# A change to a kernel

A Trainium2 kernel in raw Bass. Each change is traced through the code before it is run; then its result is given, and at the end why.

## The inputs

From the reference program:

~~~python
kernel_name = 'mk_gnn_preln_d2_gnn_r8_997d68'
~~~

The reference program's inputs, by name, type and shape:

~~~text
x: float32 [6250, 128]
src: int32 [100000]
dst: int32 [100000]
edge_attr_128: float32 [100000, 128]
L0_gnn_W1: float32 [2, 128, 128]
L0_gnn_b1: float32 [2, 128]
L0_gnn_gamma: float32 [2, 128]
L0_gnn_beta: float32 [2, 128]
L0_gnn_W2: float32 [2, 128, 128]
L0_gnn_b2: float32 [2, 128]
L1_gnn_w1a: float32 [128, 128]
L1_gnn_b1a: float32 [128]
L1_gnn_w1b: float32 [128, 128]
L1_gnn_b1b: float32 [128]
L1_gnn_eps1: float32 []
L1_gnn_w2a: float32 [128, 128]
L1_gnn_b2a: float32 [128]
L1_gnn_w2b: float32 [128, 128]
L1_gnn_b2b: float32 [128]
L1_gnn_eps2: float32 []
~~~

## The kernel

This version passes the check below. Parts that the changes do not touch are left out, as marked.

~~~python
from contextlib import ExitStack
from itertools import accumulate, groupby
from math import sqrt
import concourse.bass as bass
from concourse import mybir
ALU = mybir.AluOpType
ACT = mybir.ActivationFunctionType
AX_X = mybir.AxisListType.X
F32 = mybir.dt.float32
I32 = mybir.dt.int32
I16 = mybir.dt.int16
F16 = mybir.dt.float16
BF16 = mybir.dt.bfloat16
P = 128
NODES = 6250
EDGES = 100000
D = 128
EPP = 4
SUP = P * EPP
SUPERS = -(-EDGES // SUP)
TAIL_START = EDGES - SUP
OVERLAP = SUPERS * SUP - EDGES
SLOTS = 4
# ... lines 24 to 28 left out
BLOCKS = -(-NODES // P)
PADDED = BLOCKS * P
ACC = PADDED + WIN
GB = 4
GROUPS = -(-BLOCKS // GB)
# ... lines 34 to 38 left out
CHUNKS = COUNTED * EPP
# ... lines 40 to 68 left out
RING = 3
# ... lines 70 to 72 left out
RAW_CHUNKS = SLOTS * EPP
# ... lines 74 to 77 left out
    layer, k = divmod(n, TURNS)
# ... lines 79 to 89 left out
SPLIT = [(0, 13), (13, 25), (25, 37), (37, BLOCKS)]
HALF_B = SPLIT[1][1]
PARTS = 3
LN_EPS = 1e-5
BN_EPS = 1e-5
LAYERS = 4
assert SUPERS % SLOTS == 0 and OVERLAP % EPP == 0 and SECOND <= P
assert FIRST <= COUNTED < SUPERS and UNITS == KEPT and KEPT_TURNS % 2 == 1 and SKIP % 2 == 0
assert CB % 2 == 0 and IOTA <= 1024 and MOST_CHUNKS <= CELL_RING and EPP * D == 512
assert CBANKS == 4 and UPG * CW <= 512 and HALF_B * UPG >= CELL_RING * BLOCKS // 2
def group_blocks(g):
    return range(g * GB, min((g + 1) * GB, BLOCKS))
def group_cols(g):
    return g * GB * P, len(group_blocks(g)) * P
# ... lines 104 to 106 left out
def gnn_kernel(nc, x, src, dst, edge_attr, W1, b1, gamma, beta, W2, b2,
               w1a, b1a, w1b, b1b, eps1, w2a, b2a, w2b, b2b, eps2, out):
    with ExitStack() as ctx:
        ctx.enter_context(nc.allow_non_contiguous_dma(reason="columns of biases"))
        def sb(name, shape, dt=F32):
            return ctx.enter_context(nc.sbuf_tensor(name, shape, dt))
        def sem(name):
            return ctx.enter_context(nc.semaphore(name))
        count_store = nc.dram_tensor("count_store", [KEPT, P, CB], F16, kind="Internal").ap()
        table = nc.dram_tensor("node_table", [PADDED, D], F32, kind="Internal").ap()
        ident = sb("ident", [P, P])
        iota_c = sb("iota_c", [P, IOTA], I16)
        round_off = sb("round_off", [P, BLOCKS])
        ones_row = sb("ones_row", [1, P])
        w_first = sb("w_first", [P, LAYERS, D])
        w_second = sb("w_second", [P, LAYERS, D])
# ... lines 123 to 126 left out
        bias_last = sb("bias_last", [P, D])
# ... lines 128 to 130 left out
        hid = sb("hid", [P, PADDED])
        raw = hid[:, 0:4 * SUP].bitcast(I32).rearrange("p (t e) -> p t e", t=4)
        flt = hid[:, 4 * SUP:8 * SUP].rearrange("p (t e) -> p t e", t=4)
        src_c = hid[:, 8 * SUP:8 * SUP + CHUNKS].bitcast(I32).rearrange("p (s j) -> p s j", j=EPP)
        src_hi = hid[:, 8 * SUP + CHUNKS:8 * SUP + 2 * CHUNKS].bitcast(I32).rearrange("p (s j) -> p s j", j=EPP)
        cell_shift_f = hid[0:1, 8 * SUP + 2 * CHUNKS:8 * SUP + 3 * CHUNKS]
        RAW0 = 8 * SUP + 3 * CHUNKS + SUPERS
        raw_stats = hid[:, RAW0:RAW0 + 6 * RAW_CHUNKS].rearrange("p (c k) -> p c k", k=6)
        raw_tmp = hid[:, RAW0 + 6 * RAW_CHUNKS:RAW0 + 9 * RAW_CHUNKS].rearrange("p (k c) -> p k c", k=3)
# ... lines 140 to 145 stand in the diff
        loc_all = sb("loc_all", [P, SUPERS, EPP])
        base_f = hid[0:1, 8 * SUP + 3 * CHUNKS:8 * SUP + 3 * CHUNKS + SUPERS]
        pair_f = sb("pair_f", [1, PAIRED])
        spare = hid[0:1, 0:4 * SUP]
        unit_f = spare[:, 0:3 * KEPT].rearrange("o (k s) -> o k s", k=3)
# ... lines 151 to 154 left out
        reached_f = spare[:, PAIRED:PAIRED + BLOCKS]
# ... lines 156 to 161 left out
        rows_x = sb("rows_x", [P, BLOCKS, D])
        rows_h = sb("rows_h", [P, BLOCKS, D])
        acc = sb("acc", [P, ACC])
        hid_rows = hid[:, :].rearrange("p (b d) -> p b d", d=D)
        ln_tmp = sb("ln_tmp", [P, 3, BLOCKS])
        ln_neg_mean = sb("ln_neg_mean", [P, BLOCKS])
        ln_var = sb("ln_var", [P, BLOCKS])
        ln_rstd = sb("ln_rstd", [P, BLOCKS])
        bn_stats = sb("bn_stats", [P, GROUPS, 6])
# ... lines 171 to 176 left out
        xg = sb("xg", [P, 2, SLOTS, EPP, D])
        first_i = sb("first_i", [1, 2, WINDOWS], I32)
        hot = hid[:, 0:2 * SLOTS * EPP * WIN].rearrange("p (q u j w) -> p q u j w", q=2, u=SLOTS, j=EPP)
        late_hot = rows_h[:, :, :].rearrange("p b d -> p (b d)")[:, 0:2 * SLOTS * EPP * WIN].rearrange(
            "p (q c w) -> p q c w", q=2, w=WIN)
        cell_room = sb("cell_room", [P, max(UPG * HALF_B * CW, CELL_RING * CB)], F16)
        cells = cell_room[:, 0:CELL_RING * CB].rearrange("p (r c) -> p r c", c=CB)
        counts = [cell_room[:, 0:UPG * HALF_B * CW].rearrange("p (s c) -> p s c", s=UPG),
                  hid[:, :].bitcast(F16)[:, 0:UPG * (BLOCKS - HALF_B) * CW].rearrange("p (s c) -> p s c", s=UPG)]
        product = sb("product", [P, UPG, CW])
        count_out = sb("count_out", [P, 2, CB], F16)
# ... lines 188 to 193 stand in the diff
        RING0 = LN0 + 5 * D
        ea = xp_room[:, RING0:RING0 + 2 * RING * SLOTS * EPP * D].bitcast(F32).rearrange(
            "p (t u j d) -> p t u j d", t=RING, u=SLOTS, j=EPP)
        psG = ctx.enter_context(nc.psum_tensor("psG", [P, 4, 512], F32))
        psA = ctx.enter_context(nc.psum_tensor("psA", [P, 4, 512], F32))
        iota_bank = psG[:, 2, :].bitcast(I16)
        ea_stage = psG[:, 3, 0:EPP * D]
        params_loaded = sem("params_loaded")
        x_loaded = [sem(f"x_loaded{g}") for g in range(GROUPS)]
# ... lines 203 to 232 left out
        bias_added = sem("bias_added")
        rows_ready = sem("rows_ready")
        table_written = sem("table_written")
        cols_turned = sem("cols_turned")
        cols_ready = sem("cols_ready")
        first_done = sem("first_done")
        hid_ready = sem("hid_ready")
        bn_var_ready = sem("bn_var_ready")
        bn_std_ready = sem("bn_std_ready")
# ... lines 242 to 247 stand in the diff
        resid_ready = sem("resid_ready")
        hi_ready = sem("hi_ready")
        rest_ready = sem("rest_ready")
        mid_ready = sem("mid_ready")
# ... lines 252 to 262 left out
        ea_loaded = [sem(f"ea_loaded{t}") for t in range(RING)]
# ... lines 264 to 280 left out
        reduced = [sem(f"reduced{q}") for q in range(2)]
        added = sem("added")
        counts_used = [sem(f"counts_used{h}") for h in range(2)]
        products_out = sem("products_out")
# ... lines 285 to 291 stand in the diff
        CHUNK_ROWS = ((0, FIRST), (1, COUNTED - FIRST))
        STAT_COLS = ((0, 0, 0, 3, 2, 0), (1, 0, 3, 1, 0, 256), (2, 1, 0, 1, 1, 256), (3, 1, 1, 3, 3, 0))
        CHUNK_COLS = (((0, 0), (3, 400)), ((2, 0), (3, 432)))
        def load_rounds(eng):
            eng.wait_ge(rounds_ready, 1)
            return eng.value_load(plan_i[0:1, 0:1], min_val=1, max_val=BLOCKS)
# ... lines 298 to 312 left out
        def _(sp):
            def load_indices(arr, k, loaded):
                half = FIRST * SUP
                sp.dma_start(raw[:, k, :], arr[0:half].rearrange("(s e) -> s e", e=SUP)).then_inc(loaded, 16)
                sp.dma_start(raw[0:SECOND - 1, k + 1, :],
                             arr[half:half + (SECOND - 1) * SUP].rearrange("(s e) -> s e", e=SUP)).then_inc(loaded, 16)
                sp.dma_start(raw[SECOND - 1:SECOND, k + 1, :],
                             arr[TAIL_START:EDGES].rearrange("(s e) -> s e", s=1)).then_inc(loaded, 16)
            load_indices(src, 0, src_loaded)
            sp.wait_ge(pad_cleared, 1)
            for g in range(GROUPS):
                b0, nb = g * GB, len(group_blocks(g))
                if g < GROUPS - 1:
                    sp.dma_start(rows_x[:, b0:b0 + nb, :],
                                 x[b0 * P:(b0 + nb) * P, :].rearrange("(b p) d -> p b d", p=P)).then_inc(x_loaded[g], 16)
                else:
                    sp.dma_start(rows_x[0:LAST_BLOCK, b0, :], x[b0 * P:NODES, :]).then_inc(x_loaded[g], 16)
            load_indices(dst, 2, dst_loaded)
            for l in range(2):
                sp.dma_start(w_first[:, l, :], W1[l]).then_inc(params_loaded, 16)
                sp.dma_start(w_second[:, l, :], W2[l]).then_inc(params_loaded, 16)
                for dst_col, a in ((bias_first[:, l:l + 1], b1), (bias_second[:, l:l + 1], b2),
                                   (bn_gamma[:, l:l + 1], gamma), (bn_beta[:, l:l + 1], beta)):
                    sp.dma_start(dst_col, a[l:l + 1, :].rearrange("o d -> d o")).then_inc(params_loaded, 16)
            for k, a in enumerate((w1a, w1b, w2a, w2b)):
                sp.dma_start(w_rows[:, k, :], a).then_inc(params_loaded, 16)
# ... lines 339 to 344 stand in the diff
            def load_turn(n):
                k, t = n % TURNS, n % RING
                e0 = k * SLOTS * SUP
                most = SLOTS - 1
                sp.dma_start(ea[:, t, 0:most, :, :].rearrange("p u j d -> p u (j d)"),
# ... lines 350 to 352 left out
                sp.dma_start(ea[:, t, most, :, :].rearrange("p j d -> p (j d)"),
                             edge_attr[e1:e1 + SUP, :].rearrange("(p j) d -> p (j d)", j=EPP)
                             ).then_inc(ea_loaded[t], 16)
            def store_table(version):
                for g in range(GROUPS):
                    b0, nb = g * GB, len(group_blocks(g))
                    sp.wait_ge(rows_ready, version * LG + g + 1)
                    sp.dma_start(table_b[:, b0:b0 + nb, :], rows_h[:, b0:b0 + nb, :]).then_inc(table_written, 16)
            def edges(layer):
                for n in range(layer * TURNS, (layer + 1) * TURNS):
                    for k in units_in(turn_chunks(n)):
                        sp.wait_ge(count_evicted, k + 1)
                        sp.dma_start(count_store[k], count_out[:, k % 2, :]).then_inc(count_stored[k % 2], 16)
                    if n + RING < EDGE_TURNS:
                        sp.wait_ge(scattered[n % 2], sp.snap(rounds * (n // 2 + 1) + 1))
                        load_turn(n + RING)
            def load_half(layer, k, h):
                group = 0 if isinstance(k, int) else sp.snap(k * use).with_bounds(min_val=0, max_val=LEFT_PAIRS)
                n = sp.snap(k + groups_before(layer, pairs) + 1)
                b = (slice(0, HALF_B * CW), slice(HALF_B * CW, CB))[h]
                sp.wait_ge(counts_used[h], n)
                sp.dma_start(counts[h][:, :, :],
                             count_store[bass.DynSlice(group * UPG, UPG), :, b].rearrange("s p c -> p s c")
                             ).then_inc(counts_loaded[h], 16)
            def load_counts(layer):
                sp.wait_ge(parts_ready, (layer - 1) * NSPLIT)
                load_half(layer, 0, 1)
                with sp.Fori(0, pairs) as k:
# ... lines 381 to 384 left out
            for n in range(1, RING):
                load_turn(n)
            rounds = load_rounds(sp)
# ... lines 388 to 390 left out
            skipped, pairs, use = load_plan(sp)
            sp.wait_ge(cells_used, CHUNKS)
            for h in range(2):
                sp.wait_ge(count_stored[h], 16 * len(range(h, UNITS, 2)))
# ... lines 395 to 400 left out
            for g in range(GROUPS):
                b0, nb = g * GB, len(group_blocks(g))
                sp.wait_ge(rows_ready, LAYERS * LG + g + 1)
                if g < GROUPS - 1:
                    sp.dma_start(out[b0 * P:(b0 + nb) * P, :].rearrange("(b p) d -> p b d", p=P),
                                 rows_h[:, b0:b0 + nb, :]).then_inc(out_written, 16)
                else:
                    sp.dma_start(out[b0 * P:NODES, :], rows_h[0:LAST_BLOCK, b0, :]).then_inc(out_written, 16)
            sp.wait_ge(out_written, 16 * GROUPS)
        @block.gpsimd
        def _(pool):
            nc.gpsimd.memset(rows_x[:, BLOCKS - 1, :], 0.0).then_inc(pad_cleared, 1)
            nc.gpsimd.memset(acc[:, PADDED:ACC], 0.0).then_inc(consts_made, 1)
            nc.gpsimd.memset(small_eps[:, :], LN_EPS).then_inc(consts_made, 1)
            nc.gpsimd.memset(ident[:, :], 0.0).then_inc(consts_made, 1)
# ... lines 416 to 423 left out
            for layer in range(2):
                if layer == 1:
                    pool.wait_ge(table_written, 16 * GROUPS * 2)
                for n in range(layer * TURNS, (layer + 1) * TURNS):
                    if n == RAW_TURNS:
                        pool.wait_ge(table_written, 16 * GROUPS)
# ... lines 430 to 441 left out
            for layer in range(2, LAYERS):
                pool.wait_ge(table_written, 16 * GROUPS * (layer + 1))
# ... lines 444 to 459 left out
        def _(act):
# ... lines 461 to 466 left out
            def norm_rows(q, version):
                act.wait_ge(ln_var_ready, q + 1)
                act.activation(ln_rstd[:, :], ln_var[:, :], ACT.Sqrt, bias=small_eps[:, 0:1]).then_inc(ln_std_ready, 1)
                if version > 0:
                    act.wait_ge(table_written, 16 * LG * version)
# ... lines 472 to 490 left out
            def stage_attributes(i):
                n, u = divmod(i, SLOTS)
                if u == 0:
                    act.wait_ge(ea_loaded[n % RING], 32 * (n // RING + 1))
                act.copy(ea_stage, ea[:, n % RING, u, :, :].rearrange("p j d -> p (j d)")).then_inc(ea_staged, 1)
# ... lines 496 to 525 left out
            def counted_edges(layer):
# ... lines 527 to 532 left out
                def product_out(k, adds):
# ... lines 534 to 536 left out
                    act.copy(product[:, :, :], psA[:, 0, 0:UPG * CW].rearrange("p (s c) -> p s c", s=UPG)
# ... lines 538 to 544 left out
            def split_features(layer):
                for c in range(NSPLIT + 1):
                    if c < NSPLIT:
                        a, b = SPLIT[c]
                        act.wait_ge(rows_ready, (layer + 1) * LG)
                        act.activation(xp[:, a:b, 0, :], rows_h[:, a:b, :], ACT.Copy,
# ... lines 551 to 555 left out
            def hidden(layer, g):
                c0, w = group_cols(g)
                act.wait_ge(first_done, layer * LG + g + 1)
                bank = g % 4 if layer != 2 else g % 2
                act.activation(hid[:, c0:c0 + w], psG[:, bank, 0:w], ACT.Identity if layer < 2 else ACT.Relu,
                               bias=bias_first[:, layer:layer + 1]).then_inc(hid_ready, 1)
            def second_out(layer, g):
                c0, w = group_cols(g)
                act.wait_ge(second_done, layer * LG + g + 1)
                act.activation(acc[:, c0:c0 + w], psA[:, g % 4, 0:w], ACT.Relu,
                               bias=bias_second[:, layer:layer + 1]).then_inc(next_ready, 1)
# ... lines 567 to 575 stand in the diff
                if layer < 2:
                    for g in range(GROUPS):
                        hidden(layer, g)
                    act.wait_ge(bn_var_ready, layer + 1)
# ... lines 580 to 586 stand in the diff
                        act.activation(hid[:, c0:c0 + w], hid[:, c0:c0 + w], ACT.Relu, bias=bn_shift[:, 0:1],
                                       scale=bn_scale[:, 0:1]).then_inc(act_ready, 1)
# ... lines 589 to 595 stand in the diff
                c0, w = group_cols(g)
                act.wait_ge(cols_turned, g + 1)
                act.copy(acc[:, c0:c0 + w], psG[:, g % 4, 0:w]).then_inc(cols_ready, 1)
            centre_raw(0)
            act.wait_ge(weights_turned, 1)
            for k in range(4):
                dst_w = (w_first, w_second)[k % 2]
                act.copy(dst_w[:, 2 + k // 2, :], psG[:, 1, k * P:(k + 1) * P]).then_inc(weights_ready, 1)
            centre_raw(1)
            act.wait_ge(params_loaded, PARAMS)
# ... lines 606 to 619 left out
        def _(dve):
            steps = [0]
            def link(ins):
                steps[0] += 1
                ins.then_inc(vec, 1)
                dve.wait_ge(vec, steps[0])
# ... lines 626 to 630 left out
            def stats_of(g):
                for b in group_blocks(g):
                    last = nc.vector.bn_stats(ln_stats[:, b, :], rows_x[:, b, :])
                return last
            def norm_rows(q):
                mean = lambda k: ln_stats[:, :, 3 * k + 1]
                sq = lambda k: ln_stats[:, :, 3 * k + 2]
                nc.vector.tensor_tensor(ln_tmp[:, 0, :], mean(0), mean(1), ALU.add)
                nc.vector.tensor_tensor(ln_tmp[:, 1, :], mean(0), mean(1), ALU.subtract)
                link(nc.vector.tensor_tensor(ln_tmp[:, 2, :], sq(0), sq(1), ALU.add))
                nc.vector.tensor_scalar(ln_neg_mean[:, :], ln_tmp[:, 0, :], -0.5, None, ALU.mult)
                link(nc.vector.scalar_tensor_tensor(out=ln_var[:, :], in0=ln_tmp[:, 1, :], scalar=0.25,
                                                    in1=ln_tmp[:, 1, :], op0=ALU.mult, op1=ALU.mult))
                nc.vector.scalar_tensor_tensor(out=ln_var[:, :], in0=ln_tmp[:, 2, :], scalar=1.0 / D,
                                               in1=ln_var[:, :], op0=ALU.mult, op1=ALU.add).then_inc(ln_var_ready, 1)
                for g in range(CENTRED[q], GROUPS):
                    for b in group_blocks(g):
                        last = nc.vector.tensor_scalar(rows_h[:, b, :], rows_x[:, b, :], ln_neg_mean[:, b:b + 1], 0.0,
# ... lines 649 to 653 left out
                for g in range(GROUPS + LAG):
                    if g < GROUPS:
                        b0, nb = g * GB, len(group_blocks(g))
                        if g < CENTRED[q]:
                            dve.wait_ge(centred, q * CENTRED[0] + g + 1)
                        nc.vector.tensor_tensor(rows_h[:, b0:b0 + nb, :], rows_h[:, b0:b0 + nb, :],
                                                ln_rstd[:, b0:b0 + nb].unsqueeze(2).broadcast_to((P, nb, D)),
                                                ALU.mult).then_inc(rows_ready, 1)
                    if q == 1 and g >= LAG:
                        c0, w = group_cols(g - LAG)
                        dve.wait_ge(cols_turned, LG + g - LAG + 1)
                        nc.vector.tensor_scalar(acc[:, c0:c0 + w], psG[:, (g - LAG) % 4, 0:w], one_eps[:, 0:1], None,
                                                ALU.mult).then_inc(cols_ready, 1)
            def raw_statistics(n):
# ... lines 668 to 681 left out
                nc.vector.scalar_tensor_tensor(out=raw_var, in0=raw_tmp[:, 2, :], scalar=1.0 / D,
                                               in1=raw_var, op0=ALU.mult, op1=ALU.add).then_inc(raw_var_ready, 1)
# ... lines 684 to 703 left out
            def clear_windows(layer):
                if layer == 0:
                    dve.wait_ge(weights_ready, 4)
                dve.wait_ge(rows_ready, (layer + 1) * LG)
# ... lines 708 to 719 left out
            def windows_of(layer, n, r):
# ... lines 721 to 725 left out
                nc.vector.tensor_scalar(first_i[:, q, :], pair_f[:, pair0:pair0 + WINDOWS],
                                        round_off[0:1, bass.DynSlice(r, 1)], float(NODES),
                                        ALU.add, ALU.min).then_inc(firsts_set[q], 1)
                loc = loc_all[:, super0:super0 + SLOTS, :].rearrange("p s j -> p (s j)")
                nc.vector.scalar_tensor_tensor(
                    out=hot[:, q, :, :, :].rearrange("p u j w -> p (u j) w"),
                    in0=loc.unsqueeze(2).broadcast_to((P, SLOTS * EPP, WIN)),
                    scalar=round_off[:, bass.DynSlice(r, 1)],
                    in1=iota_bank[:, 0:WIN].unsqueeze(1).broadcast_to((P, SLOTS * EPP, WIN)),
                    op0=ALU.subtract, op1=ALU.is_equal).then_inc(hot_set[q], 1)
            def chunk_rows(n):
# ... lines 737 to 742 left out
                elif hots(n) > 2:
                    dve.wait_ge(cells_used, [c for t in range(n - RAW_TURNS) for c in turn_chunks(t)][-1] + 1)
                nc.vector.tensor_tensor(
                    src_hot[:, slot, 0:len(chunks), :],
                    iota_bank[:, 0:P].unsqueeze(1).broadcast_to((P, len(chunks), P)),
                    src_lo_all[:, chunks[0]:chunks[-1] + 1].unsqueeze(2).broadcast_to((P, len(chunks), P)),
                    ALU.is_equal).then_inc(src_hot_ready, 1)
            def chunk_cells(c):
                if c >= CELL_RING:
                    dve.wait_ge(cells_used, c - CELL_RING + 1)
                for h in range(2):
                    nc.vector.tensor_scalar(cells[:, c % CELL_RING, h * IOTA:(h + 1) * IOTA], iota_bank[:, 0:IOTA],
                                            float(h * IOTA), cell_all[:, c:c + 1], ALU.add, ALU.is_equal
                                            ).then_inc(cells_ready, 1)
            def slot_sum(n, u):
                dve.wait_ge(ea_staged, (n - RAW_TURNS) * SLOTS + u + 1)
                dve.wait_ge(gathered[n % 2][u], 16 * EPP * (n // 2 + 1))
                nc.vector.tensor_tensor(ea[:, n % RING, u, :, :].rearrange("p j d -> p (j d)"), ea_stage,
                                        xg[:, n % 2, u, :, :].rearrange("p j d -> p (j d)"),
# ... lines 762 to 767 stand in the diff
                        for c in slot_chunks(n, u):
# ... lines 769 to 774 stand in the diff
                        for u in range(SLOTS):
                            slot_sum(RAW_TURNS, u)
                end = (layer + 1) * TURNS
                for h, q in enumerate((end % 2, 1 - end % 2)):
# ... lines 779 to 788 left out
            def late_windows(layer, k, q):
# ... lines 790 to 793 left out
                with dve.Fori(0, rounds) as r:
                    add_late_windows(q, dve.snap(m + r), dve.snap(r * WINDOWS + a))
                    nc.vector.tensor_scalar(first_i[:, q, :], pair_f[:, bass.DynSlice(pair0, WINDOWS)],
                                            round_off[0:1, bass.DynSlice(r, 1)], float(NODES),
                                            ALU.add, ALU.min).then_inc(firsts_ready[q], 1)
                    loc = loc_all[:, bass.DynSlice(super0, SLOTS), :].rearrange("p s j -> p (s j)")
                    nc.vector.scalar_tensor_tensor(
                        out=late_hot[:, q, :, :], in0=loc.unsqueeze(2).broadcast_to((P, SLOTS * EPP, WIN)),
                        scalar=round_off[:, bass.DynSlice(r, 1)],
                        in1=iota_bank[:, 0:WIN].unsqueeze(1).broadcast_to((P, SLOTS * EPP, WIN)),
                        op0=ALU.subtract, op1=ALU.is_equal).then_inc(hot_ready[q], 1)
            def add_units(layer, k, adds):
# ... lines 806 to 809 left out
                for w, first in enumerate(firsts):
                    dve.wait_ge(added, dve.snap(adds + (w + 1)))
                    window_add(product[:, w, :], first, CW).then_inc(added, 1)
            def counted_edges(layer):
                dve.wait_ge(table_written, 16 * LG * (layer + 1))
# ... lines 815 to 829 left out
            def split_features(layer):
                for c in range(NSPLIT + 1):
                    if c < NSPLIT:
                        a, b = SPLIT[c]
                        dve.wait_ge(hi_ready, (layer - 2) * NSPLIT + c + 1)
                        nc.vector.scalar_tensor_tensor(out=hid_rows[:, a:b, :], in0=rows_h[:, a:b, :],
                                                       scalar=use_counts[:, 0:1], in1=xp[:, a:b, 0, :],
                                                       op0=ALU.mult, op1=ALU.subtract).then_inc(rest_ready, 1)
                    if c > 0:
                        a, b = SPLIT[c - 1]
# ... lines 840 to 845 stand in the diff
                        c0, _ = group_cols(g)
                        dve.wait_ge(hid_ready, layer * LG + g + 1)
                        last = nc.vector.bn_stats(bn_stats[:, g, :], hid[:, c0:c0 + real_cols(g)])
                    last.then_inc(bn_step, 1)
# ... lines 850 to 852 left out
                    nc.vector.reciprocal(bn_tmp[:, :], bn_std[:, :]).then_inc(bn_step, 1)
                    dve.wait_ge(bn_step, 4 * layer + 2)
                    nc.vector.tensor_tensor(bn_scale[:, :], bn_tmp[:, :], bn_gamma[:, layer:layer + 1], ALU.mult).then_inc(bn_step, 1)
                    dve.wait_ge(bn_step, 4 * layer + 3)
# ... lines 857 to 867 stand in the diff
                        if g > 0:
                            dve.wait_ge(resid_ready, g)
                            last = stats_of(g - 1)
                    link(last)
                elif layer == 3:
                    dve.wait_ge(table_written, 16 * LG * LAYERS)
                    dve.wait_ge(bias_added, 1)
                    for g in range(GROUPS):
                        b0, nb = g * GB, len(group_blocks(g))
                        dve.wait_ge(second_done, layer * LG + g + 1)
                        nc.vector.tensor_tensor(rows_h[:, b0:b0 + nb, :], rows_x[:, b0:b0 + nb, :],
# ... lines 879 to 899 stand in the diff
            for g in range(GROUPS):
                dve.wait_ge(x_loaded[g], 16)
                last = stats_of(g)
            link(last)
            norm_rows(0)
            dve.wait_ge(dst_loaded, 48)
            for h, rows in halves:
# ... lines 907 to 910 left out
                link(nc.vector.tensor_copy(f, raw[0:rows, 2 + h, :]))
                nc.vector.tensor_reduce(chunk[:, 0:EPP], by_chunk, AX_X, ALU.min)
                link(nc.vector.tensor_reduce(chunk[:, EPP:2 * EPP], by_chunk, AX_X, ALU.max))
                nc.vector.tensor_reduce(st[:, 0:1], chunk[:, 0:EPP], AX_X, ALU.min)
                link(nc.vector.tensor_reduce(st[:, 1:2], chunk[:, EPP:2 * EPP], AX_X, ALU.max))
                nc.vector.tensor_tensor(st[:, 2:3], st[:, 1:2], st[:, 0:1], ALU.subtract).then_inc(stat_ready, 1)
                nc.vector.tensor_scalar(f, f, st[:, 0:1], None, ALU.subtract).then_inc(loc_float, 1)
# ... lines 918 to 925 left out
            link(nc.vector.tensor_copy(base_f[:, :], psA[0:1, 0, 0:SUPERS]))
            pair = lambda t, k, n: t[:, 0:2 * n].rearrange("o (u k) -> o u k", k=2)[:, :, k]
            nc.vector.tensor_tensor(pair_f[:, :], pair(base_f, 0, PAIRED), pair(base_f, 1, PAIRED), ALU.min)
            link(nc.vector.tensor_tensor(last_f[:, :], base_f[:, :], psA[0:1, 1, 0:SUPERS], ALU.add))
            link(nc.vector.tensor_tensor(pair_last_f[:, :], pair(last_f, 0, PAIRED), pair(last_f, 1, PAIRED), ALU.max))
            for k in range(2):
                nc.vector.tensor_tensor(pair(shift_f, k, PAIRED), pair(base_f, k, PAIRED), pair_f[:, :],
                                        ALU.subtract).then_inc(shift_ready, 1)
            link(nc.vector.tensor_tensor(pair_last_f[:, :], pair_last_f[:, :], pair_f[:, :], ALU.subtract))
            link(nc.vector.tensor_reduce(plan_f[:, 0:1], pair_last_f[:, :], AX_X, ALU.max))
            dve.wait_ge(more_consts, 3)
            link(nc.vector.tensor_scalar(reached_f[:, :], round_off[0:1, :], plan_f[:, 0:1], None, ALU.is_le))
            link(nc.vector.tensor_reduce(plan_f[:, 1:2], reached_f[:, :], AX_X, ALU.add))
# ... lines 939 to 942 left out
            for k, m, j, nj, bank, at in STAT_COLS:
                nc.vector.tensor_copy(by_super[:, m, :, j:j + nj],
                                      psA[0:1, bank, at:at + nj * COUNTED].rearrange("o (j s) -> o s j", j=nj)
# ... lines 946 to 953 left out
            for k0, nk, c0, m in UNIT_RUNS:
                nc.vector.tensor_copy(cell_shift_f[:, c0:c0 + nk * m].rearrange("o (u c) -> o u c", c=m),
                                      unit_f[:, 0, k0:k0 + nk].unsqueeze(2).broadcast_to((1, nk, m))).then_inc(unit_step, 1)
            nc.vector.tensor_copy(unit_i[:, :], unit_f[:, 0, :])
            nc.vector.tensor_tensor(unit_f[:, 2, :], unit_f[:, 1, :], unit_f[:, 0, :], ALU.subtract).then_inc(unit_step, 1)
            dve.wait_ge(unit_step, len(STAT_COLS) + 3 * len(UNIT_RUNS) + 1)
            nc.vector.tensor_tensor(cell_shift_f.rearrange("o (s j) -> o s j", j=EPP),
                                    base_f[:, 0:COUNTED].unsqueeze(2).broadcast_to((1, COUNTED, EPP)),
                                    cell_shift_f.rearrange("o (s j) -> o s j", j=EPP), ALU.subtract).then_inc(cell_shift_ready, 1)
            link(nc.vector.tensor_reduce(plan_f[:, 2:3], unit_f[:, 2, :], AX_X, ALU.max))
# ... lines 964 to 966 left out
            nc.vector.tensor_scalar(plan_i[:, 1:2], plan_f[:, 3:4], float(SKIP), None, ALU.mult).then_inc(plan_ready, 1)
            nc.vector.tensor_scalar(plan_i[:, 2:3], plan_f[:, 3:4], -float(SKIP // 2), float(TURNS // 2), ALU.mult,
                                    ALU.add).then_inc(plan_ready, 1)
            raw_sums(1)
            dve.wait_ge(flag_turned, 1)
            nc.vector.tensor_copy(use_counts[:, :], psA[:, 2, 0:1]).then_inc(flag_ready, 1)
            dve.wait_ge(chunks_turned, 2)
            for h, rows in CHUNK_ROWS:
                bank, at = CHUNK_COLS[0][h]
                nc.vector.tensor_copy(src_c[:, h * FIRST:h * FIRST + rows, :].rearrange("p s j -> p j s"),
                                      psG[:, bank, at:at + EPP * rows].rearrange("p (j s) -> p j s", j=EPP)).then_inc(src_cells, 1)
# ... lines 978 to 982 left out
            for h, rows in CHUNK_ROWS:
                bank, at = CHUNK_COLS[1][h]
                part = slice(h * FIRST, h * FIRST + rows)
                nc.vector.scalar_tensor_tensor(
                    out=cell_all[:, :].rearrange("p (s j) -> p j s", j=EPP)[:, :, part],
                    in0=src_hi.rearrange("p s j -> p j s")[:, :, part], scalar=float(CW),
                    in1=psG[:, bank, at:at + EPP * rows].rearrange("p (j s) -> p j s", j=EPP),
                    op0=ALU.mult, op1=ALU.add).then_inc(src_cells, 1)
            dve.wait_ge(src_cells, 6)
            dve.wait_ge(cell_shift_turned, 2)
            for bank in range(2):
                part = slice(bank * 512, min(CHUNKS, (bank + 1) * 512))
                nc.vector.tensor_tensor(cell_all[:, part], cell_all[:, part], psA[:, bank, 0:part.stop - part.start],
                                        ALU.add).then_inc(src_cells, 1)
            dve.wait_ge(src_cells, 8)
            dve.wait_ge(shift_turned, 1)
            link(nc.vector.tensor_tensor(loc_all[:, :, :], loc_all[:, :, :],
                                         psG[:, 1, 0:SUPERS].unsqueeze(2).broadcast_to((P, SUPERS, EPP)), ALU.add))
            link(nc.vector.memset(loc_all[0:OVERLAP // EPP, SUPERS - 1, :], -1.0))
            dve.wait_ge(params_loaded, PARAMS)
            for k in range(2):
                link(nc.vector.tensor_scalar(one_eps[:, k:k + 1], eps_col[:, k:k + 1], 1.0, None, ALU.add))
# ... lines 1005 to 1009 left out
            dve.wait_ge(more_consts, 3)
            for layer in range(LAYERS):
                if layer in (0, 2):
                    dve.wait_ge(cols_ready, (layer // 2 + 1) * LG)
# ... lines 1014 to 1020 stand in the diff
                    edges(layer)
                else:
                    split_features(layer)
                    counted_edges(layer)
# ... lines 1025 to 1028 left out
        def _(pe):
# ... lines 1030 to 1035 left out
            def turn_indices(tables, ready, bank0, done):
                for h, rows in ((0, FIRST), (1, SECOND)):
                    pe.wait_ge(ready, h + 1)
                    for j in range(EPP):
                        last = nc.tensor.transpose(psG[:, bank0 + h, j * P:j * P + rows],
                                                   flt[0:rows, tables + h, j::EPP], ident[0:rows, 0:rows])
# ... lines 1042 to 1044 left out
            def turn_rows(q):
                for g in range(GROUPS):
                    pe.wait_ge(rows_ready, (0, 2)[q] * LG + g + 1)
                    if g >= 4:
                        pe.wait_ge(cols_ready, q * LG + g - 3)
                    for k, b in enumerate(group_blocks(g)):
                        last = nc.tensor.transpose(psG[:, g % 4, k * P:(k + 1) * P], rows_h[:, b, :], ident[:, :])
                    last.then_inc(cols_turned, 1)
            def build_counts(n):
                chunks = turn_chunks(n)
                for i, c in enumerate(chunks):
# ... lines 1056 to 1062 left out
                    for bank in range(CBANKS):
                        c0 = bank * 512
                        w = min(512, CB - c0)
                        last = nc.tensor.matmul(psA[:, bank, 0:w], src_hot[:, hots(n) % 2, i, :],
                                                cells[:, c % CELL_RING, c0:c0 + w], start=(c == first), stop=(c == end - 1))
                    last.then_inc(cells_used, 1)
            def edge_windows(layer, n):
                q, t = n % 2, n % RING
# ... lines 1071 to 1085 left out
            def multiply_counts(layer, k, h):
                out_cols = psA[:, 0, 0:UPG * CW].rearrange("p (s c) -> p s c", s=UPG)
# ... lines 1088 to 1092 left out
                blocks = (range(0, HALF_B), range(HALF_B, BLOCKS))[h]
                for i, b in enumerate(blocks):
                    for part in range(PARTS):
                        last = nc.tensor.matmul(out_cols, xp[:, b, part, :], counts[h][:, :, i * CW:(i + 1) * CW],
                                                start=(b == 0 and part == 0), stop=(b == BLOCKS - 1 and part == PARTS - 1))
                last.then_inc(counts_used[h], 1)
            def late_windows(layer, k, q):
# ... lines 1100 to 1102 left out
                with pe.Fori(0, rounds) as r:
                    pe.wait_ge(hot_ready[q], pe.snap(m + r))
                    for h, slots in enumerate(HALVES):
# ... lines 1106 to 1121 left out
            def mlp(layer):
                if layer < 2:
                    pe.wait_ge(window_added, pe.snap(rounds * ((layer + 1) * TURNS * WINDOWS) + ((layer + 1) * 2 * WINDOWS + 1)))
                    pe.wait_ge(count_evicted, LAYER_UNITS[layer])
                else:
                    pe.wait_ge(added, pe.snap(adds_before(layer + 1, pairs, rounds) + 1))
# ... lines 1128 to 1138 stand in the diff
                            first_product(layer, g, g % 2, 2)
                        if LAG <= g < GROUPS + LAG:
                            second_product(layer, g - LAG)
                        if g >= 2 * LAG:
                            to_rows(layer, g - 2 * LAG, 2 + g % 2, 2)
                else:
                    for g in range(GROUPS + LAG):
                        if g < GROUPS:
                            first_product(layer, g, g % 4, 4)
                        if g >= LAG:
                            last_product(layer, g - LAG)
            def first_product(layer, g, bank, banks):
                c0, w = group_cols(g)
                if g >= banks:
                    pe.wait_ge(hid_ready, layer * LG + g - banks + 1)
                nc.tensor.matmul(psG[:, bank, 0:w], w_first[:, layer, :], acc[:, c0:c0 + w],
                                 start=True, stop=True).then_inc(first_done, 1)
            def second_product(layer, g):
                c0, w = group_cols(g)
                pe.wait_ge(act_ready if layer < 2 else hid_ready, layer * LG + g + 1)
                if g >= 4:
# ... lines 1160 to 1165 stand in the diff
                    pe.wait_ge(rows_ready, LAYERS * LG + g - 3)
                for k, b in enumerate(group_blocks(g)):
                    last = nc.tensor.matmul(psA[:, g % 4, k * P:(k + 1) * P], hid[:, b * P:(b + 1) * P],
                                            w_second[:, layer, :], start=True, stop=True)
                last.then_inc(second_done, 1)
# ... lines 1171 to 1177 stand in the diff
                    last = nc.tensor.transpose(psG[:, bank, k * P:(k + 1) * P], acc[:, b * P:(b + 1) * P], ident[:, :])
                last.then_inc(rows_turned, 1)
            turn_rows(0)
            pe.wait_ge(params_loaded, PARAMS)
            pe.wait_ge(cols_ready, LG)
            for k in range(4):
                last = nc.tensor.transpose(psG[:, 1, k * P:(k + 1) * P], w_rows[:, k, :], ident[:, :])
# ... lines 1185 to 1187 left out
            for h, rows in ((0, FIRST), (1, SECOND)):
                for k, col in ((0, 0), (1, 2)):
                    last = nc.tensor.matmul(psA[0:1, k, h * FIRST:h * FIRST + rows], win_stat[0:rows, h, col:col + 1],
                                            ident[0:rows, 0:rows], start=(h == 0), stop=True, skip_group_check=True)
            for h, rows in CHUNK_ROWS:
                for k, m, j, nj, bank, at in STAT_COLS:
                    for i in range(nj):
                        c0 = at + i * COUNTED + h * FIRST
                        col = m * EPP + j + i
                        last = nc.tensor.matmul(psA[0:1, bank, c0:c0 + rows], chunk_stat[0:rows, h, col:col + 1],
                                                ident[0:rows, 0:rows], start=(h == 0), stop=True, skip_group_check=True)
# ... lines 1199 to 1205 left out
            for k in range(2):
                for h, rows in CHUNK_ROWS:
                    bank, at = CHUNK_COLS[k][h]
                    for j in range(EPP):
                        last = nc.tensor.transpose(psG[:, bank, at + j * rows:at + (j + 1) * rows],
                                                   flt[0:rows, 2 * k + h, j * P:(j + 1) * P], ident[0:rows, 0:rows])
                last.then_inc(chunks_turned, 1)
            pe.wait_ge(cell_shift_ready, 1)
            for bank in range(2):
                part = slice(bank * 512, min(CHUNKS, (bank + 1) * 512))
                nc.tensor.matmul(psA[:, bank, 0:part.stop - part.start], ones_row[0:1, :], cell_shift_f[0:1, part],
                                 start=True, stop=True).then_inc(cell_shift_turned, 1)
            pe.wait_ge(flag_ready, 1)
            nc.tensor.matmul(psA[:, 2, 0:1], ones_row[0:1, :], plan_f[0:1, 3:4], start=True, stop=True).then_inc(flag_turned, 1)
# ... lines 1220 to 1249 left out
~~~

## The check

Each version is built for the chip and then run in the instruction-level simulator with its race detector on. The run must end, and the outputs must be finite and agree with the reference within bounds. A version can fail by a data race, a semaphore race, a deadlock, NaN or inf, wrong values, a read of memory that it has not written, or a refusal by the build. The simulator fills memory that was never written with NaN and refuses most reads of bytes that still belong to an earlier tile. The race detector takes semaphore waits and drains, with what follows from them, as order. Queue order serves between TensorE's matmuls and transposes, except in the row-tile case below; on another engine it does not order a compute instruction's write after an earlier compute instruction's read, whatever the distance. It also counts as data races, when nothing orders them, two engines on one PSUM bank and 32-partition quadrant, reads included; two matmuls from different row tiles of one tiling mode into one bank and quadrant; and two Pool instructions in which different Q7 cores both read or both write the same 16 partitions, the cores being counted from each operand's start partition. A wait on an engine's compute instruction covers its earlier compute instructions. Most reads of SBUF or PSUM bytes last written under another tensor's name are refused, padding included.

## Change 1, to the kernel above

~~~diff
--- before.py
+++ after.py
@@ -140,6 +140,8 @@
         raw_neg_mean = hid[:, RAW0 + 9 * RAW_CHUNKS:RAW0 + 10 * RAW_CHUNKS]
         raw_var = hid[:, RAW0 + 10 * RAW_CHUNKS:RAW0 + 11 * RAW_CHUNKS]
         raw_rstd = hid[:, RAW0 + 11 * RAW_CHUNKS:RAW0 + 12 * RAW_CHUNKS]
+        BIAS0 = RAW0 + 12 * RAW_CHUNKS
+        bias_rows = hid[0:PARTS, BIAS0:BIAS0 + D]
         chunk_stat = sb("chunk_stat", [P, 2, 2 * EPP])
         win_stat = sb("win_stat", [P, 2, 3])
         src_all = sb("src_all", [P, SUPERS + SLOTS, EPP], I32)
@@ -188,6 +190,10 @@
         xp_room = sb("xp_room", [P, BLOCKS * PARTS * D], BF16)
         xp = xp_room[:, :].rearrange("p (b q d) -> p b q d", q=PARTS, d=D)
         w_rows = xp_room[:, 0:8 * D].bitcast(F32).rearrange("p (k d) -> p k d", d=D)
+        bias_split = xp_room[0:PARTS, 0:PARTS * D].rearrange("p (q d) -> p q d", q=PARTS)
+        bias_rest = xp_room[0:PARTS, PARTS * D:(PARTS + 2) * D].bitcast(F32)
+        bias_parts = xp_room[0:PARTS, (PARTS + 2) * D:(PARTS + 3) * D]
+        part_ones = xp_room[0:PARTS, (PARTS + 3) * D:(PARTS + 4) * D]
         src_hot = xp_room[:, 8 * D:(8 + 2 * MOST_CHUNKS) * D].bitcast(F16).rearrange("p (h j d) -> p h j d", h=2, d=D)
         LN0 = (8 + 2 * MOST_CHUNKS) * D
         ln_stats = xp_room[:, LN0:LN0 + 12 * BLOCKS].bitcast(F32).rearrange("p (b k) -> p b k", k=6)
@@ -242,6 +248,8 @@
         bn_ready = sem("bn_ready")
         act_ready = sem("act_ready")
         second_done = sem("second_done")
+        row_product_done = sem("row_product_done")
+        bias_parts_ready = sem("bias_parts_ready")
         next_ready = sem("next_ready")
         rows_turned = sem("rows_turned")
         acc_scaled = sem("acc_scaled")
@@ -285,7 +293,7 @@
         hot_ready = [sem(f"hot_ready{q}") for q in range(2)]
         table_b = table.rearrange("(b p) d -> p b d", p=P)
         LG = GROUPS
-        PARAMS = 16 * (2 * 6 + 4 + 3 + 1 + 2)
+        PARAMS = 16 * (2 * 6 + 4 + 3 + 1 + 2 + 1)
         CENTRED = (GROUPS - 4, GROUPS)
         LAG = 2
         NSPLIT = len(SPLIT)
@@ -339,6 +347,7 @@
             for dst_col, a in ((bias_first[:, 2:3], b1a), (bias_second[:, 2:3], b1b), (bias_first[:, 3:4], b2a)):
                 sp.dma_start(dst_col, a.rearrange("(d o) -> d o", o=1)).then_inc(params_loaded, 16)
             sp.dma_start(bias_last[:, :], b2b.rearrange("(o d) -> o d", o=1).broadcast_to((P, D))).then_inc(params_loaded, 16)
+            sp.dma_start(bias_rows, b2[0:1, :].broadcast_to((PARTS, D))).then_inc(params_loaded, 16)
             for k, a in enumerate((eps1, eps2)):
                 sp.dma_start(eps_col[:, k:k + 1],
                              a.rearrange("(o e) -> o e", o=1).broadcast_to((P, 1))).then_inc(params_loaded, 16)
@@ -567,9 +576,9 @@
             def rows_out(layer, g):
                 b0, nb = g * GB, len(group_blocks(g))
                 if g == 0:
-                    act.wait_ge(table_written, 16 * LG * (1, None, 3)[layer])
-                act.wait_ge(rows_turned, layer * LG + g + 1)
-                bank = g % 4 if layer != 2 else 2 + g % 2
+                    act.wait_ge(table_written, 16 * LG * 3)
+                act.wait_ge(rows_turned, (layer - 1) * LG + g + 1)
+                bank = 2 + g % 2
                 act.copy(rows_h[:, b0:b0 + nb, :], psG[:, bank, 0:nb * P].rearrange("p (b d) -> p b d", d=D)
                          ).then_inc(rows_ready, 1)
             def mlp(layer):
@@ -580,7 +589,7 @@
                     act.activation(bn_std[:, :], bn_mv[:, 1:2], ACT.Sqrt, bias=small_eps[:, 0:1]).then_inc(bn_std_ready, 1)
                     act.wait_ge(bn_ready, layer + 1)
                     act.wait_ge(hid_ready, (layer + 1) * LG)
-                behind = (LAG + 2, LAG - 1, 2 * LAG + 1, 0)[layer]
+                behind = (GROUPS, LAG - 1, 2 * LAG + 1, 0)[layer]
                 for g in range(GROUPS + behind):
                     if g < GROUPS and layer < 2:
                         c0, w = group_cols(g)
@@ -589,7 +598,7 @@
                     elif g < GROUPS:
                         hidden(layer, g)
                     if g >= behind and layer != 3:
-                        (second_out if layer == 1 else rows_out)(layer, g - behind)
+                        (second_out if layer < 2 else rows_out)(layer, g - behind)
             act.wait_ge(consts_made, 4)
             norm_rows(0, 0)
             for g in range(GROUPS):
@@ -762,6 +771,8 @@
                                         ALU.add).then_inc(summed, 1)
             def edges(layer):
                 clear_windows(layer)
+                if layer == 1:
+                    dve.wait_ge(next_ready, LG)
                 for n in range(layer * TURNS, (layer + 1) * TURNS):
                     chunk_rows(n)
                     for u in range(SLOTS):
@@ -769,6 +780,8 @@
                             chunk_cells(c)
                         if n > RAW_TURNS:
                             slot_sum(n, u)
+                    if n == RING + 1:
+                        split_bias()
                     with dve.Fori(0, rounds) as r:
                         windows_of(layer, n, r)
                     if n == 0:
@@ -840,6 +853,16 @@
                         dve.wait_ge(mid_ready, (layer - 2) * NSPLIT + c)
                         nc.vector.tensor_tensor(xp[:, a:b, 2, :], hid_rows[:, a:b, :], xp[:, a:b, 1, :],
                                                 ALU.subtract).then_inc(parts_ready, 1)
+            def split_bias():
+                link(nc.vector.tensor_copy(bias_split[:, 0, :], bias_rows))
+                link(nc.vector.tensor_tensor(bias_rest, bias_rows, bias_split[:, 0, :], ALU.subtract))
+                link(nc.vector.tensor_copy(bias_split[:, 1, :], bias_rest))
+                link(nc.vector.tensor_tensor(bias_split[:, 2, :], bias_rest, bias_split[:, 1, :], ALU.subtract))
+                link(nc.vector.tensor_scalar(bias_parts, bias_split[:, 0, :], ident[0:PARTS, 0:1], None, ALU.mult))
+                for k in range(1, PARTS):
+                    link(nc.vector.scalar_tensor_tensor(out=bias_parts, in0=bias_split[:, k, :], scalar=ident[0:PARTS, k:k + 1],
+                                                        in1=bias_parts, op0=ALU.mult, op1=ALU.add))
+                nc.vector.memset(part_ones, 1.0).then_inc(bias_parts_ready, 1)
             def mlp(layer):
                 if layer < 2:
                     for g in range(GROUPS):
@@ -857,11 +880,19 @@
                     nc.vector.tensor_tensor(bn_tmp[:, :], bn_mv[:, 0:1], bn_scale[:, :], ALU.mult).then_inc(bn_step, 1)
                     dve.wait_ge(bn_step, 4 * layer + 4)
                     nc.vector.tensor_tensor(bn_shift[:, :], bn_beta[:, layer:layer + 1], bn_tmp[:, :], ALU.subtract).then_inc(bn_ready, 1)
-                if layer == 1:
+                if layer == 0:
+                    dve.wait_ge(table_written, 16 * LG)
+                    for g in range(GROUPS):
+                        b0, nb = g * GB, len(group_blocks(g))
+                        dve.wait_ge(row_product_done, g + 1)
+                        nc.vector.tensor_scalar(rows_h[:, b0:b0 + nb, :],
+                                                psA[:, g % 4, 0:nb * P].rearrange("p (b d) -> p b d", d=D), 0.0, None,
+                                                ALU.max).then_inc(rows_ready, 1)
+                elif layer == 1:
                     for g in range(GROUPS + 1):
                         if g < GROUPS:
                             b0, nb = g * GB, len(group_blocks(g))
-                            dve.wait_ge(rows_turned, layer * LG + g + 1)
+                            dve.wait_ge(rows_turned, (layer - 1) * LG + g + 1)
                             nc.vector.tensor_tensor(rows_x[:, b0:b0 + nb, :], rows_x[:, b0:b0 + nb, :],
                                                     psG[:, g % 4, 0:nb * P].rearrange("p (b d) -> p b d", d=D), ALU.add
                                                     ).then_inc(resid_ready, 1)
@@ -879,21 +910,20 @@
                                                 psA[:, g % 4, 0:nb * P].rearrange("p (b d) -> p b d", d=D), ALU.add
                                                 ).then_inc(rows_ready, 1)
                 else:
-                    if layer == 2:
-                        nc.vector.tensor_tensor(rows_x[:, :, :], rows_x[:, :, :],
-                                                bias_last[:, :].unsqueeze(1).broadcast_to((P, BLOCKS, D)),
-                                                ALU.add).then_inc(bias_added, 1)
+                    nc.vector.tensor_tensor(rows_x[:, :, :], rows_x[:, :, :],
+                                            bias_last[:, :].unsqueeze(1).broadcast_to((P, BLOCKS, D)),
+                                            ALU.add).then_inc(bias_added, 1)
                     behind = LAG + 1
-                    for g in range(GROUPS + (behind if layer == 2 else 0)):
+                    for g in range(GROUPS + behind):
                         if g < GROUPS:
                             c0, w = group_cols(g)
                             dve.wait_ge(second_done, layer * LG + g + 1)
                             nc.vector.tensor_scalar(acc[:, c0:c0 + w], psA[:, g % 4, 0:w],
                                                     bias_second[:, layer:layer + 1], 0.0,
                                                     ALU.add, ALU.max).then_inc(next_ready, 1)
-                        if layer == 2 and g >= behind:
+                        if g >= behind:
                             c0, w = group_cols(g - behind)
-                            dve.wait_ge(rows_turned, layer * LG + g - behind + 1)
+                            dve.wait_ge(rows_turned, (layer - 1) * LG + g - behind + 1)
                             nc.vector.tensor_scalar(acc[:, c0:c0 + w], acc[:, c0:c0 + w], one_eps[:, 1:2], None,
                                                     ALU.mult).then_inc(acc_scaled, 1)
             dve.wait_ge(pad_cleared, 1)
@@ -1014,7 +1044,6 @@
                     dve.wait_ge(consts_made, 4)
                 elif layer == 1:
                     skipped, pairs, use = load_plan(dve)
-                    dve.wait_ge(next_ready, 1 * LG)
                 else:
                     dve.wait_ge(acc_scaled, LG)
                 if layer < 2:
@@ -1128,11 +1157,19 @@
                 if layer < 2:
                     for g in range(GROUPS):
                         first_product(layer, g, g % 4, 4)
-                    for g in range(GROUPS + LAG):
-                        if g < GROUPS:
+                    if layer == 0:
+                        pe.wait_ge(bias_parts_ready, 1)
+                        for g in range(GROUPS):
+                            row_product(g)
+                        pe.wait_ge(rows_ready, 2 * LG)
+                        for g in range(GROUPS):
                             second_product(layer, g)
-                        if g >= LAG:
-                            to_rows(layer, g - LAG, (g - LAG) % 4, 4)
+                    else:
+                        for g in range(GROUPS + LAG):
+                            if g < GROUPS:
+                                second_product(layer, g)
+                            if g >= LAG:
+                                to_rows(layer, g - LAG, (g - LAG) % 4, 4)
                 elif layer == 2:
                     for g in range(GROUPS + 2 * LAG):
                         if g < GROUPS:
@@ -1160,6 +1197,18 @@
                     pe.wait_ge(next_ready, layer * LG + g - 3)
                 nc.tensor.matmul(psA[:, g % 4, 0:w], w_second[:, layer, :], hid[:, c0:c0 + w],
                                  start=True, stop=True).then_inc(second_done, 1)
+            def row_product(g):
+                blocks = group_blocks(g)
+                pe.wait_ge(act_ready, g + 1)
+                if g >= 4:
+                    pe.wait_ge(rows_ready, LG + g - 3)
+                nc.tensor.matmul(psA[:, g % 4, 0:len(blocks) * P], part_ones,
+                                 bias_parts.unsqueeze(1).broadcast_to((PARTS, len(blocks), D)),
+                                 start=True, stop=False, skip_group_check=True)
+                for k, b in enumerate(blocks):
+                    last = nc.tensor.matmul(psA[:, g % 4, k * P:(k + 1) * P], hid[:, b * P:(b + 1) * P], w_second[:, 0, :],
+                                            start=False, stop=True, skip_group_check=True)
+                last.then_inc(row_product_done, 1)
             def last_product(layer, g):
                 pe.wait_ge(hid_ready, layer * LG + g + 1)
                 if g >= 4:
@@ -1171,7 +1220,7 @@
             def to_rows(layer, g, bank, banks):
                 pe.wait_ge(next_ready, layer * LG + g + 1)
                 if g >= banks:
-                    pe.wait_ge(resid_ready if layer == 1 else rows_ready, {0: 1, 1: 0, 2: 3}[layer] * LG + g - banks + 1)
+                    pe.wait_ge(resid_ready if layer == 1 else rows_ready, {1: 0, 2: 3}[layer] * LG + g - banks + 1)
                 else:
                     pe.wait_ge(hid_ready, (layer + 1) * LG if layer < 2 else layer * LG + g + 1)
                 for k, b in enumerate(group_blocks(g)):
~~~

### Trace

1. Hunks in order.
- `bias_rows`: three rows of `hid` at `BIAS0`.
- `bias_split`, `bias_rest`, `bias_parts`, `part_ones`: views of `xp_room` columns 0 to 7D, partitions 0 to 2.
- Two semaphores: `row_product_done`, `bias_parts_ready`.
- `PARAMS` gains 16; SP gains one DMA of `b2[0:1, :]`.
- ACT: `rows_out` serves only layer 2; layer 0 uses `second_out` with `behind = GROUPS`.
- DVE: the `next_ready` wait moves from before `edges(1)` to after `clear_windows(1)`; `split_bias` runs at turn `RING + 1`; `mlp(0)` writes `rows_h` from psA.
- PE: `row_product` is new, then `second_product`; layer 0 loses `to_rows`; `rows_turned` bases drop by LG.

2. Does `bias_rows` fit in `hid`, which is 49 × 128 = 6272 wide? SUP = 512 and SUPERS = 196. `COUNTED` is not printed. `CHUNK_COLS` puts a region at 400 before one at 432 in bank 3, so 4(COUNTED − FIRST) ≤ 32. FIRST ≤ 128 as a row count, so COUNTED ≤ 136 and CHUNKS ≤ 544. RAW0 ≤ 4096 + 1632 + 196 = 5924, BIAS0 ≤ 6116, end ≤ 6244. It fits.

3. Who could overwrite `bias_rows` before turn 4? `raw_rstd` ends exactly at BIAS0. `hot` covers 32·WIN columns from 0. `WIN` is left out; `late_hot` inside a 6272-wide buffer bounds it by 196, so the exact gap is not printed. A WIN of 128 ends at 4096. Nothing printed reaches BIAS0. `hidden(0, g)` overwrites the region only after `first_done`, and PE issues that after `window_added` of all layer 0 turns, which DVE adds after the split.

4. Is the DMA awaited? Transfers: 12 + 4 + 3 + 1 + 1 + 2 = 23, and PARAMS = 16 × 23. DVE executes `dve.wait_ge(params_loaded, PARAMS)` before its layer loop. The full count means that all data landed.

5. The `xp_room` views lie under `w_rows` (0 to 8D). Could DVE overwrite weights still being transposed? `clear_windows(0)` waits `weights_ready, 4`; ACT makes those after `weights_turned`. PE's reads are complete. `src_hot` starts at 8D, above `part_ones` (6D to 7D). Layer 2 writes `xp` only after `rows_ready` 3·LG, well after the row products. The underlying tensor name is the same throughout. `ident` is covered by `consts_made, 4`.

6. `split_bias` arithmetic: s0 = bf16(b), rest = b − s0 in fp32, s1 = bf16(rest), s2 = rest − s1. `bias_parts` at partition p sums split k times `ident[p, k]`, so it holds part p. Every dependent pair is separated by `link`. The last memset raises `bias_parts_ready`, and a wait on it covers the earlier DVE instructions. All operands start at partition 0; the fp32 view starts at byte 768, aligned. `link` is called outside the dynamic loop, so its Python count holds, and turn 4 occurs once.

7. `row_product(0)`: K = 3, M = 128, moving [3, 4, 128] with a zero step, 512 columns of one bank. Output [node, d] = s0 + s1 + s2 = b[d]. Four fp32 matmuls with `start=False` follow. The Trainium skill's PSUM page says that a first matmul clears the bank's bits over its quadrants and sets those it writes, so all four then add. Group 12 has one block: 128 columns written and added. The orientation matches `last_product`: `hid` block stationary, `w_second` moving.
Does K = 3 followed by K = 128 form two row tiles? Both start at row 0, and they are not different row tiles of one tiling mode. Queue order serves. The output is written as [128, 512] against a rank-3 moving operand of the same element count; whether the builder wants equal rank is not shown.

8. psA reuse in layer 0. PE waits `count_evicted` before the MLP. For g = 4, bank 0: `rows_ready` ≥ LG + 1, DVE's read of group 0. For g = 12: LG + 9, the read of group 8. `rows_ready, 2 * LG` then precedes all `second_product` calls. Their own g ≥ 4 wait, `next_ready` ≥ g − 3, covers ACT's reads. DVE and ACT never share a bank with PE unordered here.

9. `rows_h` overwrite: DVE waits `table_written` 16·LG for the store, and `cols_ready` LG earlier for `turn_rows(0)`. Gathers from the old table finished before the last `slot_sum`, so `store_table(1)` is still behind them. The relu by `max 0` equals the old DVE relu (`ALU.max` with 0.0).

10. Removing `to_rows(0)` removes PE's waits on `next_ready` up to 13. PE may leave `second_product(12)` with ACT still reading psA groups 9 to 12. Can `build_counts` of layer 1 write psA too soon? It reads `src_hot` made by `chunk_rows(n)`, which DVE issues after `dve.wait_ge(next_ready, LG)`. PE's wait lines are left out, but that produced operand orders it after ACT's last read. `hot` in `hid` is likewise written after that wait, by which time `second_product` has read `hid`. Window additions to `acc` also follow it.

11. The exception is `clear_windows(1)`, now ahead of the wait; its body is left out. Printed: it waits `rows_ready` 2·LG. psG in layer 0 is no longer used after `hidden`, whose `hid_ready` DVE awaited for every group. If it touches psG (iota, window banks), it is ordered. A touch of psA, `hid` or `acc` columns would race with the second products, but no printed line shows one.

12. Deadlock check. ACT: 13 relus, then `second_out` 0 to 12. PE: row products need act_ready; second products need DVE's 13 rows; `second_out` follows. DVE waits LG of `next_ready` afterwards. No cycle.

13. Counts. `rows_turned`: layer 1 uses 0 to LG, layer 2 LG to 2·LG, matched in ACT, DVE and both callers. `rows_ready` still gains LG in layer 0, `next_ready` LG, `second_done` LG. `mlp` branches on DVE remain 0, 1, 3 and else = 2, so dropping `if layer == 2` changes nothing. `resid_ready` base 0 for layer 1 holds.

14. Weighing: no fault follows from the printed lines. The riskiest new access is ACT's late psA and `hid` overlap with layer 1, closed by `dve.wait_ge(next_ready, LG)` inside `edges`. Residual doubts are the unseen `clear_windows` body and the rank of the bias matmul. A pass is forecast.

Verdict before the run: it passes the check (chance of passing: 80 in 100).

### Result

The version passed the check. It also gave the right result on a Trainium2 chip.

## Why change 1 passed

A near version deadlocked:

~~~text
DeadlockException: Deadlock detected!
simulate(): machine quiescent with 37 timeline(s) still parked — deadlock:
  core 0 I-18005: parked on SemWait { wait: SyncWait { sync_type: semaphore, id: 159, ant_name: Some("rows_turned"), wait_mode: sem_ge_imm, wait_value: Some(14), wait_reg: None }, receive_overhead_ns: 7 }
  core 0 I-27322: parked on SemWait { wait: SyncWait { sync_type: semaphore, id: 161, ant_name: Some("resid_ready"), wait_mode: sem_ge_imm, wait_value: Some(1), wait_reg: None }, receive_overhead_ns: 29 }
[cut]
~~~

From that version to this one:

~~~diff
--- before.py
+++ after.py
@@ -578,5 +578,5 @@
                 if g == 0:
                     act.wait_ge(table_written, 16 * LG * 3)
-                act.wait_ge(rows_turned, layer * LG + g + 1)
+                act.wait_ge(rows_turned, (layer - 1) * LG + g + 1)
                 bank = 2 + g % 2
                 act.copy(rows_h[:, b0:b0 + nb, :], psG[:, bank, 0:nb * P].rearrange("p (b d) -> p b d", d=D)
@@ -893,5 +893,5 @@
                         if g < GROUPS:
                             b0, nb = g * GB, len(group_blocks(g))
-                            dve.wait_ge(rows_turned, layer * LG + g + 1)
+                            dve.wait_ge(rows_turned, (layer - 1) * LG + g + 1)
                             nc.vector.tensor_tensor(rows_x[:, b0:b0 + nb, :], rows_x[:, b0:b0 + nb, :],
                                                     psG[:, g % 4, 0:nb * P].rearrange("p (b d) -> p b d", d=D), ALU.add
@@ -924,5 +924,5 @@
                         if g >= behind:
                             c0, w = group_cols(g - behind)
-                            dve.wait_ge(rows_turned, layer * LG + g - behind + 1)
+                            dve.wait_ge(rows_turned, (layer - 1) * LG + g - behind + 1)
                             nc.vector.tensor_scalar(acc[:, c0:c0 + w], acc[:, c0:c0 + w], one_eps[:, 1:2], None,
                                                     ALU.mult).then_inc(acc_scaled, 1)
~~~

The rebased `rows_turned` counts are where this could most easily have broken. With layer 0's `to_rows` removed, only layers 1 and 2 increment `rows_turned`, 13 times each (49 blocks in groups of 4), so 26 in all. The line that keeps layer 1 right is `dve.wait_ge(rows_turned, (layer - 1) * LG + g + 1)`: group 0 waits for 1.

The near version kept `layer * LG + g + 1`, so its first layer 1 wait asked for 14. The message shows exactly that wait, parked in I-18005. PE performs `to_rows` for groups 0 to 3, which brings `rows_turned` to 4. For group 4 it then waits for `resid_ready` at 4 - 4 + 1 = 1, the wait parked in I-27322. DVE raises `resid_ready` only after its own wait, so each waits for the other.

The other two differing lines would have asked for 27 in layer 2, when at most 26 could come (not run, since layer 1 stops first). The rule comes from the code and the message: a semaphore wait must be within the increments that can precede it.

The moved `dve.wait_ge(next_ready, LG)` is the other important order: it holds back layer 1's operands until ACT has read the last layer 0 banks.

The trace in hindsight. The forecast was right. Step 13 covers the near version's fault: it counts `rows_turned` as 0 to LG in layer 1 and LG to 2·LG in layer 2, and finds the waits matched. Step 10 closes the psA and `hid` overlap after the removed `to_rows` waits. Step 3 rests partly on the unprinted `WIN`, with 128 only as an example; step 11 rests on the left-out body of `clear_windows`, and step 10 on an operand order because PE's wait lines are left out. The simulator pass settles for this build the rank doubt of step 7 and, for the simulator's race check, step 11's. The chip run gave the right result too.

To carry over. When a change removes one layer's increments of a semaphore that counts across layers, recount the total and rebase every wait on it, on each engine. Then list the orders that the removed block's own waits supplied and find the line that now supplies each.
